# A change to a kernel

A Trainium2 kernel in Tile for eight cores. Each change is traced through the code before it is run; then its result is given, and at the end why.

## The kernel

This version passes the check below.

~~~python
import concourse.bass as bass
import concourse.tile as tile
from concourse import mybir
from concourse.kernels.custom_comms.mesh import tile_mesh_allgather_device
AF = mybir.ActivationFunctionType
ALU = mybir.AluOpType
AX = mybir.AxisListType
F32 = mybir.dt.float32
BF = mybir.dt.bfloat16
P = 128
C = 256
T = 512
H = 16
D = 16
E = 8
I = 352
CH = (0, 128, 224)
BIG = 4.0e6
CAP = 64
def input_shard_spec():
    ax = ("core_a", "core_b", "hbm")
    return {
        "x": (ax, None, None),
        "ctx_2048": (ax, None, None),
        "mask_Bx1x2048_fk1": (ax, None, None),
    }
def kernel(tc, ins, outs):
    nc = tc.nc
    x = ins["x"][0]
    ctx = ins["ctx_2048"][0]
    mask = ins["mask_Bx1x2048_fk1"][0]
    out = outs[0]
    from contextlib import ExitStack
    with ExitStack() as st:
        cst = st.enter_context(tc.sbuf_pool(name="cst", bufs=1))
        wp = st.enter_context(tc.sbuf_pool(name="wp", bufs=1))
        act = st.enter_context(tc.sbuf_pool(name="act", bufs=1))
        wk = st.enter_context(tc.sbuf_pool(name="wk", bufs=2))
        x_sb = act.tile([P, 2, T], BF, name="x_sb")
        c_sb = act.tile([P, 2, T], BF, name="c_sb")
        mT = cst.tile([P, 4], BF, name="mT")
        mTf = cst.tile([P, 4], F32, name="mTf")
        bqk = cst.tile([P, 2, 4], F32, name="bqk")
        bqkh = cst.tile([P, 2, 4], BF, name="bqkh")
        bvr = cst.tile([1, C], BF, name="bvr")
        ones = cst.tile([1, P], BF, name="ones")
        rw_sb = cst.tile([E, T], BF, name="rw_sb")
        wT = {n: wp.tile([P, 2, C], BF, name="wT" + n) for n in "kqv"}
        for k in range(2):
            nc.scalar.dma_start(out=x_sb[:, k, :], in_=x[k * P:(k + 1) * P, :])
        nc.scalar.dma_start(out=c_sb[:], in_=ctx.rearrange("(k p) t -> p k t", p=P))
        for n in "kqv":
            nc.sync.dma_start_transpose(out=wT[n][:], in_=ins["L0_xattn_W" + n][:, :])
        nc.vector.memset(bqkh[:], 0.0)
        nc.vector.memset(ones[:], 1.0)
        for n_i, n in enumerate(("L0_xattn_bk", "L0_xattn_bq")):
            src = ins[n].rearrange("(g j d) -> j d g", g=4, j=4)
            for j in range(4):
                nc.gpsimd.dma_start(out=bqkh[32 * j:32 * j + 16, n_i, :], in_=src[j])
        nc.gpsimd.dma_start(out=bvr[:], in_=ins["L0_xattn_bv"].rearrange("(o c) -> o c", o=1))
        nc.gpsimd.dma_start(out=mT[:], in_=mask.rearrange("o (k p) -> p (o k)", p=P))
        nc.gpsimd.dma_start(out=rw_sb[:], in_=ins["L0_ffn_router_w"][:, :])
        wg = [wp.tile([P, 4, 2 * I], BF, name=f"wg{p}") for p in range(4)] + [wp.tile([P, 4, I], BF, name="wg4")]
        wu = [wp.tile([P, 4, 2 * I], BF, name=f"wu{p}") for p in range(4)] + [wp.tile([P, 4, I], BF, name="wu4")]
        wd = [wp.tile([P, 3, 2 * T], BF, name=f"wd{p}") for p in range(4)] + [wp.tile([P, 3, T], BF, name="wd4")]
        def load_w(p):
            if p == 4:
                sg, su, sd = ins["L0_ffn_shared_gate"], ins["L0_ffn_shared_up"], ins["L0_ffn_shared_down"]
            else:
                sg, su = (ins[n][2 * p:2 * p + 2].rearrange("e i h -> (e i) h") for n in ("L0_ffn_w_gate", "L0_ffn_w_up"))
                sd = ins["L0_ffn_w_down"][2 * p:2 * p + 2].rearrange("e h i -> (e h) i")
            nc.sync.dma_start_transpose(out=wg[p][:], in_=sg[:, :])
            nc.sync.dma_start_transpose(out=wu[p][:], in_=su[:, :])
            nc.sync.dma_start_transpose(out=wd[p][:, 0:2, :], in_=sd[:, 0:256])
            nc.sync.dma_start_transpose(out=wd[p][:, 2:3, :], in_=sd[:, 224:352])
        for p in (4, 0, 1, 2, 3):
            load_w(p)
        ident = cst.tile([P, P], BF, name="ident")
        nc.gpsimd.memset(ident[:], 1.0)
        nc.gpsimd.affine_select(out=ident[:], in_=ident[:], pattern=[[-1, P]], base=0,
                                channel_multiplier=1, compare_op=ALU.is_equal, fill=0.0)
        ident32 = cst.tile([P, P], F32, name="ident32")
        triu = cst.tile([P, P], BF, name="triu")
        iot = cst.tile([P, E, CAP], BF, name="iot")
        nc.gpsimd.memset(ident32[:], 1.0)
        nc.gpsimd.affine_select(out=ident32[:], in_=ident32[:], pattern=[[-1, P]], base=0,
                                channel_multiplier=1, compare_op=ALU.is_equal, fill=0.0)
        nc.gpsimd.memset(triu[:], 1.0)
        nc.gpsimd.affine_select(out=triu[:], in_=triu[:], pattern=[[1, P]], base=0,
                                channel_multiplier=-1, compare_op=ALU.is_ge, fill=0.0)
        nc.gpsimd.iota(iot[:], pattern=[[0, E], [1, CAP]], base=1, channel_multiplier=0,
                       allow_small_or_imprecise_dtypes=True)
        wqp = wp.tile([P, 2, H, 32], BF, name="wqp")
        wkp = wp.tile([P, 2, H, 32], BF, name="wkp")
        nc.vector.memset(wkp[:], 0.0)
        nc.vector.memset(wqp[:], 0.0)
        nc.vector.tensor_copy(wkp[:, :, :, 0:16], wT["k"][:].rearrange("p k (h d) -> p k h d", d=D))
        nc.vector.tensor_copy(wqp[:, :, :, 0:16], wT["q"][:].rearrange("p k (h d) -> p k h d", d=D))
        qp = act.tile([P, 4, T], BF, name="qp")
        kp = act.tile([P, 4, T], BF, name="kp")
        va = act.tile([P, 4, H, 17], BF, name="va")
        qin = act.tile([P, 2, T], BF, name="qin")
        rwT = cst.tile([P, 4, E], F32, name="rwT")
        mhalf = cst.tile([P, 1], F32, name="mhalf")
        nc.gpsimd.memset(mhalf[:], -0.5)
        def layernorm(src, dst):
            s6 = wk.tile([P, 6], F32, name="s6")
            mv = wk.tile([P, 2], F32, name="mv")
            rs = wk.tile([P, 1], F32, name="rs")
            nc.vector.bn_stats(out=s6[:], in_=src)
            nc.vector.bn_aggr(out=mv[:], in_=s6[:])
            nc.vector.tensor_scalar(out=rs[:], in0=mv[:, 1:2], scalar1=1e-5, scalar2=None, op0=ALU.add)
            nc.gpsimd.tensor_tensor(out=rs[:], in0=rs[:], in1=mhalf[:], op=ALU.pow)
            nc.vector.tensor_scalar(out=dst, in0=src, scalar1=mv[:, 0:1], scalar2=rs[:], op0=ALU.subtract, op1=ALU.mult)
        for k in range(2):
            layernorm(x_sb[:, k, :], qin[:, k, :])
        nc.vector.tensor_copy(bqk[:], bqkh[:])
        nc.vector.tensor_copy(mTf[:], mT[:])
        ps_s = st.enter_context(tc.psum_pool(name="ps_s", bufs=5))
        ps_o = st.enter_context(tc.psum_pool(name="ps_o", bufs=1))
        ps_m = st.enter_context(tc.psum_pool(name="ps_m", bufs=2))
        def proj(wpad, n_i, src, dst, g):
            pt = ps_m.tile([P, T], F32, name="m")
            for k in range(2):
                nc.tensor.matmul(pt[:], lhsT=wpad[:, k, 4 * g:4 * g + 4, :].rearrange("p h d -> p (h d)"),
                                 rhs=src[:, k, :], start=(k == 0), stop=(k == 1))
            nc.vector.tensor_scalar(out=dst[:, g, :], in0=pt[:], scalar1=bqk[:, n_i, g:g + 1], scalar2=None, op0=ALU.add)
        def projk(g):
            proj(wkp, 0, c_sb, kp, g)
        def projq(g):
            proj(wqp, 1, qin, qp, g)
        def vproj(sc):
            pt = ps_m.tile([P, T], F32, name="m")
            for k in range(2):
                nc.tensor.matmul(pt[:, 0:C], lhsT=c_sb[:, k, sc * P:(sc + 1) * P], rhs=wT["v"][:, k, :],
                                 start=(k == 0), stop=False)
            nc.tensor.matmul(pt[:, 0:C], lhsT=ones[:], rhs=bvr[:], start=False, stop=True)
            nc.vector.tensor_scalar(out=va[:, sc, :, 0:16], in0=pt[:, 0:C].rearrange("p (h d) -> p h d", d=D),
                                    scalar1=mTf[:, sc:sc + 1], scalar2=None, op0=ALU.mult)
            nc.vector.tensor_copy(va[:, sc, :, 16:17], mT[:, sc:sc + 1].unsqueeze(2).to_broadcast([P, H, 1]))
        on = act.tile([P, 4, 2, P], F32, name="on")
        res = act.tile([P, 2, T], F32, name="res")
        osb = act.tile([P, 2, T], BF, name="osb")
        every = [act.tile([P, 8, T], BF, name=f"every{i}") for i in range(2)]
        pw = st.enter_context(tc.sbuf_pool(name="pw", bufs=3))
        pes, ots = {}, {}
        def scores(i):
            g, sc = divmod(i, 4)
            pe = pes[i] = pw.tile([P, 4, T], BF, name="pe")
            tiles = []
            for j in range(4):
                sps = ps_s.tile([P, T], F32, name="s")
                nc.tensor.matmul(sps[:], lhsT=kp[32 * j:32 * j + 32, g, sc * P:(sc + 1) * P],
                                 rhs=qp[32 * j:32 * j + 32, g, :], start=True, stop=True)
                nc.scalar.activation(out=pe[:, j, :], in_=sps[:], func=AF.Exp, scale=0.25)
        def av(i):
            g, sc = divmod(i, 4)
            if sc == 0:
                ots[g] = ps_o.tile([P, 4, 4, 17], F32, name="o")
            ot, pe = ots[g], pes.pop(i)
            for j in range(4):
                for t4 in range(4):
                    first = sc == 0 and j == 0 and t4 == 0
                    last = sc == 3 and j == 3 and t4 == 3
                    nc.tensor.matmul(ot[:, t4, j, :], lhsT=pe[:, j, t4 * P:(t4 + 1) * P],
                                     rhs=va[:, sc, 4 * g + j, :], start=first, stop=last, skip_group_check=True)
            if sc == 3:
                rc = wk.tile([P, 4, 4, 1], F32, name="rc")
                nc.vector.tensor_scalar(out=rc[:], in0=ot[:, :, :, 16:17], scalar1=1e-37, scalar2=None, op0=ALU.max)
                nc.vector.reciprocal(rc[:], rc[:])
                nc.vector.tensor_tensor(out=rc[:], in0=rc[:], in1=mT[:].unsqueeze(2).unsqueeze(3).to_broadcast([P, 4, 4, 1]), op=ALU.mult)
                tile_i, off = g // 2, (g % 2) * 64
                nc.vector.tensor_tensor(out=on[:, :, tile_i, off:off + 64].rearrange("p k (j d) -> p k j d", d=D),
                                        in0=ot[:, :, :, 0:16], in1=rc[:].to_broadcast([P, 4, 4, 16]), op=ALU.mult)
        KC = (P, 96, P)
        def ffn_tile(m):
            xa = ps_m.tile([P, T], F32, name="m")
            for t4 in range(4):
                nc.tensor.transpose(xa[:, t4 * P:(t4 + 1) * P], on[:, t4, m, :], ident32[:])
            yield
            x2 = wk.tile([P, T], F32, name="x2")
            nc.vector.tensor_tensor(out=x2[:], in0=xa[:], in1=x_sb[:, m, :], op=ALU.add)
            xn = wk.tile([P, T], F32, name="xn2")
            layernorm(x2[:], xn[:])
            xb = wk.tile([P, T], BF, name="xb")
            xtp = ps_m.tile([P, T], F32, name="m")
            for t4 in range(4):
                nc.tensor.transpose(xtp[:, t4 * P:(t4 + 1) * P], xn[:, t4 * P:(t4 + 1) * P], ident32[:])
            yield
            xT32 = wk.tile([P, 4, P], F32, name="xT32")
            xT = wk.tile([P, 4, P], BF, name="xT")
            nc.vector.tensor_copy(xT32[:], xtp[:].rearrange("p (k n) -> p k n", k=4))
            nc.scalar.copy(out=xT[:], in_=xtp[:].rearrange("p (k n) -> p k n", k=4))
            nc.vector.tensor_copy(xb[:], xn[:])
            lg = ps_m.tile([P, T], F32, name="m")
            for k in range(4):
                nc.tensor.matmul(lg[:, 0:E], lhsT=xT32[:, k, :], rhs=rwT[:, k, :], start=(k == 0), stop=(k == 3))
            yield
            mx = wk.tile([P, 8], F32, name="mx")
            nm = wk.tile([P, 1], F32, name="nm")
            lgs = wk.tile([P, E], F32, name="lgs")
            msk = wk.tile([P, E], BF, name="msk")
            pr = wk.tile([P, E], F32, name="pr")
            sm = wk.tile([P, 1], F32, name="sm")
            cbh = wk.tile([P, E], BF, name="cbh")
            posm = wk.tile([P, E], F32, name="posm")
            nc.vector.max(out=mx[:], in_=lg[:, 0:E])
            nc.vector.tensor_scalar(out=msk[:], in0=lg[:, 0:E], scalar1=mx[:, 1:2], scalar2=None, op0=ALU.is_ge)
            nc.vector.tensor_copy(lgs[:], lg[:, 0:E])
            pp = ps_m.tile([P, T], F32, name="m")
            nc.tensor.matmul(pp[:, 0:E], lhsT=triu[:], rhs=msk[:], start=True, stop=True)
            yield
            nc.vector.tensor_tensor(out=posm[:], in0=pp[:, 0:E], in1=msk[:], op=ALU.mult)
            oh = wk.tile([P, E, CAP], BF, name="oh")
            nc.vector.tensor_tensor(out=oh[:], in0=iot[:], in1=posm[:].unsqueeze(2).to_broadcast([P, E, CAP]), op=ALU.is_equal)
            xg = wk.tile([P, 4, E * CAP], BF, name="xg")
            for k in range(4):
                gx = ps_m.tile([P, T], F32, name="m")
                nc.tensor.matmul(gx[:], lhsT=xb[:, k * P:(k + 1) * P], rhs=oh[:].rearrange("p e c -> p (e c)"), start=True, stop=True)
                if k % 2:
                    nc.vector.tensor_copy(xg[:, k, :], gx[:])
                else:
                    nc.scalar.copy(out=xg[:, k, :], in_=gx[:])
                if k % 2:
                    yield
            gs = ps_m.tile([P, 3, P], F32, name="m")
            us = ps_m.tile([P, 3, P], F32, name="m")
            for dst, w in ((gs, wg[4]), (us, wu[4])):
                for j in range(3):
                    for k in range(4):
                        nc.tensor.matmul(dst[:, j, :], lhsT=w[:, k, CH[j]:CH[j] + P], rhs=xT[:, k, :],
                                         start=(k == 0), stop=(k == 3))
            yield
            ths = wk.tile([P, 3, P], F32, name="ths")
            nc.scalar.activation(out=ths[:], in_=gs[:], func=AF.Tanh, scale=0.5)
            hs = wk.tile([P, 3, P], BF, name="hs")
            nc.vector.scalar_tensor_tensor(out=hs[:], in0=ths[:], scalar=1.0, in1=us[:], op0=ALU.add, op1=ALU.mult)
            nc.vector.tensor_scalar(out=nm[:], in0=mx[:, 0:1], scalar1=-1.0, scalar2=None, op0=ALU.mult)
            nc.scalar.activation(out=pr[:], in_=lgs[:], func=AF.Exp, bias=nm[:], accum_out=sm[:])
            nc.vector.reciprocal(sm[:], sm[:])
            nc.vector.scalar_tensor_tensor(out=cbh[:], in0=pr[:], scalar=sm[:], in1=msk[:], op0=ALU.mult, op1=ALU.mult)
            ohc = wk.tile([P, E, CAP], BF, name="ohc")
            nc.vector.tensor_tensor(out=ohc[:], in0=oh[:], in1=cbh[:].unsqueeze(2).to_broadcast([P, E, CAP]), op=ALU.mult)
            otp = ps_m.tile([P, 4, P], BF, name="m")
            for p in range(4):
                nc.tensor.transpose(otp[:, p, :], ohc[:, 2 * p:2 * p + 2, :].rearrange("p e c -> p (e c)"), ident[:])
            yield
            ohT = wk.tile([P, 4, P], BF, name="ohT")
            nc.vector.tensor_copy(ohT[:], otp[:])
            ysb = wk.tile([P, 4, T], BF, name="ysb")
            for p in range(4):
                he = wk.tile([P, 2, 3, CAP], BF, name="he")
                for h in range(2):
                    e = 2 * p + h
                    gu = ps_m.tile([P, 2, 3, CAP], F32, name="m")
                    for w_i, w in enumerate((wg[p], wu[p])):
                        for j in range(3):
                            for k in range(4):
                                nc.tensor.matmul(gu[:, w_i, j, :], lhsT=w[:, k, h * I + CH[j]:h * I + CH[j] + P],
                                                 rhs=xg[:, k, e * CAP:(e + 1) * CAP], start=(k == 0), stop=(k == 3))
                    th = wk.tile([P, 3, CAP], F32, name="th")
                    nc.scalar.activation(out=th[:], in_=gu[:, 0], func=AF.Tanh, scale=0.5)
                    nc.vector.scalar_tensor_tensor(out=he[:, h], in0=th[:], scalar=1.0, in1=gu[:, 1], op0=ALU.add, op1=ALU.mult)
                    yield
                yp = ps_m.tile([P, T], F32, name="m")
                for j in range(3):
                    for h in range(2):
                        nc.tensor.matmul(yp[h * 64:h * 64 + 64, :], lhsT=he[0:KC[j], h, j, :],
                                         rhs=wd[p][0:KC[j], j, h * T:(h + 1) * T], start=(j == 0), stop=(j == 2))
                if p % 2:
                    nc.vector.tensor_copy(ysb[:, p, :], yp[:])
                else:
                    nc.scalar.copy(out=ysb[:, p, :], in_=yp[:])
                yield
            acc = ps_m.tile([P, T], F32, name="m")
            for j in range(3):
                nc.tensor.matmul(acc[:], lhsT=hs[0:KC[j], j, :], rhs=wd[4][0:KC[j], j, :], start=(j == 0), stop=False)
            for p in range(4):
                nc.tensor.matmul(acc[:], lhsT=ohT[:, p, :], rhs=ysb[:, p, :], start=False, stop=(p == 3))
            nc.gpsimd.tensor_tensor(out=res[:, m, :], in0=x2[:], in1=xn[:], op=ALU.add)
            nc.vector.scalar_tensor_tensor(out=osb[:, m, :], in0=acc[:], scalar=0.5, in1=res[:, m, :], op0=ALU.mult, op1=ALU.add)
        def send(m):
            tile_mesh_allgather_device(tc, every[m][:], osb[:, m, :], "R p f -> S p R f", replica_groups=[list(range(8))])
            nc.sync.dma_start(out=out[:, m * P:(m + 1) * P, :].rearrange("r p f -> p r f"), in_=every[m][:])
        def rwprep():
            rps = ps_m.tile([P, 4, E], BF, name="m")
            for k in range(4):
                nc.tensor.transpose(rps[:, k, :], rw_sb[:, k * P:(k + 1) * P], ident[0:E, 0:E])
            nc.vector.tensor_copy(rwT[:], rps[:])
        def step(gen, n=1):
            for _ in range(n):
                if next(gen, StopIteration) is StopIteration:
                    return False
            return True
        f0, f1 = ffn_tile(0), ffn_tile(1)
        fill = {0: [lambda: vproj(1), lambda: projk(1)], 1: [lambda: vproj(2), lambda: projq(1)],
                2: [lambda: vproj(3), lambda: projk(2)], 3: [lambda: projq(2)],
                4: [lambda: projk(3)], 5: [lambda: projq(3)], 6: [rwprep]}
        with tc.manual_schedule(engines={mybir.EngineType.PE}):
            projk(0)
            projq(0)
            scores(0)
            vproj(0)
            for i in range(16):
                if i < 15:
                    scores(i + 1)
                av(i)
                for fn in fill.get(i, ()):
                    fn()
                if i >= 8:
                    step(f0, 1)
            step(f0, 2)
            while True:
                a = step(f1)
                b = step(f0)
                if not a:
                    break
            while step(f0):
                pass
        send(0)
        send(1)
~~~

## The check

Each version is built for the chip and then run in the instruction-level simulator with its race detector on. The run must end, and the outputs must be finite and agree with the reference within bounds. A version can fail by a data race, a semaphore race, a deadlock, NaN or inf, wrong values, a read of memory that it has not written, or a refusal by the build. The simulator fills memory that was never written with NaN and refuses most reads of bytes that still belong to an earlier tile. Tile gives a tile its slot at its first write; tiles of one tag take their slots in the order in which the code first writes them, while other ready work may be reordered; a deadlock over slots is found when the kernel is built. The race detector takes semaphore waits and drains, with what follows from them, as order. Queue order serves between TensorE's matmuls and transposes, except in the row-tile case below; on another engine it does not order a compute instruction's write after an earlier compute instruction's read, whatever the distance. It also counts as data races, when nothing orders them, two engines on one PSUM bank and 32-partition quadrant, reads included; two matmuls from different row tiles of one tiling mode into one bank and quadrant; and two Pool instructions in which different Q7 cores both read or both write the same 16 partitions, the cores being counted from each operand's start partition. A wait on an engine's compute instruction covers its earlier compute instructions. Most reads of SBUF or PSUM bytes last written under another tensor's name are refused, padding included.

## Change 1, to the kernel above

~~~diff
--- before.py
+++ after.py
@@ -38,28 +38,23 @@
         wk = st.enter_context(tc.sbuf_pool(name="wk", bufs=2))
         x_sb = act.tile([P, 2, T], BF, name="x_sb")
         c_sb = act.tile([P, 2, T], BF, name="c_sb")
-        mT = cst.tile([P, 4], BF, name="mT")
-        mTf = cst.tile([P, 4], F32, name="mTf")
-        bqk = cst.tile([P, 2, 4], F32, name="bqk")
-        bqkh = cst.tile([P, 2, 4], BF, name="bqkh")
-        bvr = cst.tile([1, C], BF, name="bvr")
+        rows = cst.tile([1, 2 * C + C + T], BF, name="rows")
+        colf = cst.tile([P, 12], F32, name="colf")
+        browp = cst.tile([1, 2 * H, 32], BF, name="browp")
         ones = cst.tile([1, P], BF, name="ones")
         rw_sb = cst.tile([E, T], BF, name="rw_sb")
+        mhalf = cst.tile([P, 1], F32, name="mhalf")
         wT = {n: wp.tile([P, 2, C], BF, name="wT" + n) for n in "kqv"}
-        for k in range(2):
-            nc.scalar.dma_start(out=x_sb[:, k, :], in_=x[k * P:(k + 1) * P, :])
-        nc.scalar.dma_start(out=c_sb[:], in_=ctx.rearrange("(k p) t -> p k t", p=P))
-        for n in "kqv":
-            nc.sync.dma_start_transpose(out=wT[n][:], in_=ins["L0_xattn_W" + n][:, :])
-        nc.vector.memset(bqkh[:], 0.0)
-        nc.vector.memset(ones[:], 1.0)
-        for n_i, n in enumerate(("L0_xattn_bk", "L0_xattn_bq")):
-            src = ins[n].rearrange("(g j d) -> j d g", g=4, j=4)
-            for j in range(4):
-                nc.gpsimd.dma_start(out=bqkh[32 * j:32 * j + 16, n_i, :], in_=src[j])
-        nc.gpsimd.dma_start(out=bvr[:], in_=ins["L0_xattn_bv"].rearrange("(o c) -> o c", o=1))
-        nc.gpsimd.dma_start(out=mT[:], in_=mask.rearrange("o (k p) -> p (o k)", p=P))
-        nc.gpsimd.dma_start(out=rw_sb[:], in_=ins["L0_ffn_router_w"][:, :])
+        wqp = wp.tile([P, 2, H, 32], BF, name="wqp")
+        wkp = wp.tile([P, 2, H, 32], BF, name="wkp")
+        qp = act.tile([P, 4, T], BF, name="qp")
+        kp = act.tile([P, 4, T], BF, name="kp")
+        va = act.tile([P, 4, H, 17], BF, name="va")
+        qin = act.tile([P, 2, T], BF, name="qin")
+        rwT = cst.tile([P, 4, E], BF, name="rwT")
+        bvr = rows[:, 2 * C:3 * C]
+        mrow = rows[:, 3 * C:3 * C + T]
+        mTf = colf[:, 8:12]
         wg = [wp.tile([P, 4, 2 * I], BF, name=f"wg{p}") for p in range(4)] + [wp.tile([P, 4, I], BF, name="wg4")]
         wu = [wp.tile([P, 4, 2 * I], BF, name=f"wu{p}") for p in range(4)] + [wp.tile([P, 4, I], BF, name="wu4")]
         wd = [wp.tile([P, 3, 2 * T], BF, name=f"wd{p}") for p in range(4)] + [wp.tile([P, 3, T], BF, name="wd4")]
@@ -73,36 +68,6 @@
             nc.sync.dma_start_transpose(out=wu[p][:], in_=su[:, :])
             nc.sync.dma_start_transpose(out=wd[p][:, 0:2, :], in_=sd[:, 0:256])
             nc.sync.dma_start_transpose(out=wd[p][:, 2:3, :], in_=sd[:, 224:352])
-        for p in (4, 0, 1, 2, 3):
-            load_w(p)
-        ident = cst.tile([P, P], BF, name="ident")
-        nc.gpsimd.memset(ident[:], 1.0)
-        nc.gpsimd.affine_select(out=ident[:], in_=ident[:], pattern=[[-1, P]], base=0,
-                                channel_multiplier=1, compare_op=ALU.is_equal, fill=0.0)
-        ident32 = cst.tile([P, P], F32, name="ident32")
-        triu = cst.tile([P, P], BF, name="triu")
-        iot = cst.tile([P, E, CAP], BF, name="iot")
-        nc.gpsimd.memset(ident32[:], 1.0)
-        nc.gpsimd.affine_select(out=ident32[:], in_=ident32[:], pattern=[[-1, P]], base=0,
-                                channel_multiplier=1, compare_op=ALU.is_equal, fill=0.0)
-        nc.gpsimd.memset(triu[:], 1.0)
-        nc.gpsimd.affine_select(out=triu[:], in_=triu[:], pattern=[[1, P]], base=0,
-                                channel_multiplier=-1, compare_op=ALU.is_ge, fill=0.0)
-        nc.gpsimd.iota(iot[:], pattern=[[0, E], [1, CAP]], base=1, channel_multiplier=0,
-                       allow_small_or_imprecise_dtypes=True)
-        wqp = wp.tile([P, 2, H, 32], BF, name="wqp")
-        wkp = wp.tile([P, 2, H, 32], BF, name="wkp")
-        nc.vector.memset(wkp[:], 0.0)
-        nc.vector.memset(wqp[:], 0.0)
-        nc.vector.tensor_copy(wkp[:, :, :, 0:16], wT["k"][:].rearrange("p k (h d) -> p k h d", d=D))
-        nc.vector.tensor_copy(wqp[:, :, :, 0:16], wT["q"][:].rearrange("p k (h d) -> p k h d", d=D))
-        qp = act.tile([P, 4, T], BF, name="qp")
-        kp = act.tile([P, 4, T], BF, name="kp")
-        va = act.tile([P, 4, H, 17], BF, name="va")
-        qin = act.tile([P, 2, T], BF, name="qin")
-        rwT = cst.tile([P, 4, E], F32, name="rwT")
-        mhalf = cst.tile([P, 1], F32, name="mhalf")
-        nc.gpsimd.memset(mhalf[:], -0.5)
         def layernorm(src, dst):
             s6 = wk.tile([P, 6], F32, name="s6")
             mv = wk.tile([P, 2], F32, name="mv")
@@ -112,19 +77,71 @@
             nc.vector.tensor_scalar(out=rs[:], in0=mv[:, 1:2], scalar1=1e-5, scalar2=None, op0=ALU.add)
             nc.gpsimd.tensor_tensor(out=rs[:], in0=rs[:], in1=mhalf[:], op=ALU.pow)
             nc.vector.tensor_scalar(out=dst, in0=src, scalar1=mv[:, 0:1], scalar2=rs[:], op0=ALU.subtract, op1=ALU.mult)
+        order = st.enter_context(tc.manual_schedule(engines={mybir.EngineType.PE, mybir.EngineType.Pool, mybir.EngineType.SP}))
+        nc.sync.dma_start(out=x_sb[:], in_=x.rearrange("(k p) t -> p k t", p=P))
+        nc.scalar.dma_start(out=c_sb[:], in_=ctx.rearrange("(k p) t -> p k t", p=P))
+        for n in "kqv":
+            nc.sync.dma_start_transpose(out=wT[n][:], in_=ins["L0_xattn_W" + n][:, :])
+        nc.scalar.dma_start(out=rw_sb[:], in_=ins["L0_ffn_router_w"][:, :])
+        for p in (4, 0, 1, 2, 3):
+            load_w(p)
+        nc.gpsimd.dma_start(out=rows[:, 0:C], in_=ins["L0_xattn_bk"].rearrange("(o c) -> o c", o=1))
+        nc.gpsimd.dma_start(out=rows[:, C:2 * C], in_=ins["L0_xattn_bq"].rearrange("(o c) -> o c", o=1))
+        nc.gpsimd.dma_start(out=mrow, in_=mask[:, :])
+        nc.gpsimd.dma_start(out=bvr, in_=ins["L0_xattn_bv"].rearrange("(o c) -> o c", o=1))
+        nc.gpsimd.memset(mhalf[:], -0.5)
+        nc.gpsimd.memset(wqp[:], 0.0)
+        nc.vector.memset(browp[:], 0.0)
+        nc.vector.memset(ones[:], 1.0)
+        nc.vector.memset(wkp[:], 0.0)
+        nc.vector.tensor_copy(wkp[:, :, :, 0:16], wT["k"][:].rearrange("p k (h d) -> p k h d", d=D))
+        nc.vector.tensor_copy(browp[:, :, 0:16], rows[:, 0:2 * C].rearrange("p (h d) -> p h d", d=D))
         for k in range(2):
             layernorm(x_sb[:, k, :], qin[:, k, :])
-        nc.vector.tensor_copy(bqk[:], bqkh[:])
-        nc.vector.tensor_copy(mTf[:], mT[:])
+        nc.vector.tensor_copy(wqp[:, :, :, 0:16], wT["q"][:].rearrange("p k (h d) -> p k h d", d=D))
+        ident = cst.tile([P, P], BF, name="ident")
+        ident32 = cst.tile([P, P], F32, name="ident32")
+        triu = cst.tile([P, P], BF, name="triu")
+        iot = cst.tile([P, E, CAP], BF, name="iot")
+        nc.gpsimd.memset(ident[:], 1.0)
+        nc.gpsimd.affine_select(out=ident[:], in_=ident[:], pattern=[[-1, P]], base=0,
+                                channel_multiplier=1, compare_op=ALU.is_equal, fill=0.0)
+        nc.gpsimd.memset(ident32[:], 1.0)
+        nc.gpsimd.affine_select(out=ident32[:], in_=ident32[:], pattern=[[-1, P]], base=0,
+                                channel_multiplier=1, compare_op=ALU.is_equal, fill=0.0)
+        nc.gpsimd.memset(triu[:], 1.0)
+        nc.gpsimd.affine_select(out=triu[:], in_=triu[:], pattern=[[1, P]], base=0,
+                                channel_multiplier=-1, compare_op=ALU.is_ge, fill=0.0)
+        nc.gpsimd.iota(iot[:], pattern=[[0, E], [1, CAP]], base=1, channel_multiplier=0,
+                       allow_small_or_imprecise_dtypes=True)
         ps_s = st.enter_context(tc.psum_pool(name="ps_s", bufs=5))
         ps_o = st.enter_context(tc.psum_pool(name="ps_o", bufs=1))
         ps_m = st.enter_context(tc.psum_pool(name="ps_m", bufs=2))
+        tail = [0, 0]
+        def mt(shape, dt):
+            if not tail[0]:
+                return ps_m.tile(shape, dt, name="m")
+            tail[1] += 1
+            return ps_s.tile(shape, dt, name="s") if tail[1] % 7 < 5 else ps_m.tile(shape, dt, name="m")
+        def evac(out, in_, n):
+            if tail[0] and n % 2 == 0:
+                nc.scalar.copy(out=out, in_=in_)
+            else:
+                nc.vector.tensor_copy(out, in_)
+        def cols():
+            pt = ps_m.tile([P, T], F32, name="m")
+            for n in range(8):
+                nc.tensor.matmul(pt[:, n:n + 1], lhsT=browp[:, 4 * n:4 * n + 4, :].rearrange("p h d -> p (h d)"), rhs=ones[:, 0:1],
+                                 start=True, stop=True)
+            for n in range(4):
+                nc.tensor.matmul(pt[:, 8 + n:9 + n], lhsT=mrow[:, n * P:(n + 1) * P], rhs=ones[:, 0:1], start=True, stop=True)
+            nc.vector.tensor_copy(colf[:], pt[:, 0:12])
         def proj(wpad, n_i, src, dst, g):
             pt = ps_m.tile([P, T], F32, name="m")
             for k in range(2):
                 nc.tensor.matmul(pt[:], lhsT=wpad[:, k, 4 * g:4 * g + 4, :].rearrange("p h d -> p (h d)"),
                                  rhs=src[:, k, :], start=(k == 0), stop=(k == 1))
-            nc.vector.tensor_scalar(out=dst[:, g, :], in0=pt[:], scalar1=bqk[:, n_i, g:g + 1], scalar2=None, op0=ALU.add)
+            nc.vector.tensor_scalar(out=dst[:, g, :], in0=pt[:], scalar1=colf[:, 4 * n_i + g:4 * n_i + g + 1], scalar2=None, op0=ALU.add)
         def projk(g):
             proj(wkp, 0, c_sb, kp, g)
         def projq(g):
@@ -134,10 +151,10 @@
             for k in range(2):
                 nc.tensor.matmul(pt[:, 0:C], lhsT=c_sb[:, k, sc * P:(sc + 1) * P], rhs=wT["v"][:, k, :],
                                  start=(k == 0), stop=False)
-            nc.tensor.matmul(pt[:, 0:C], lhsT=ones[:], rhs=bvr[:], start=False, stop=True)
+            nc.tensor.matmul(pt[:, 0:C], lhsT=ones[:], rhs=bvr, start=False, stop=True)
             nc.vector.tensor_scalar(out=va[:, sc, :, 0:16], in0=pt[:, 0:C].rearrange("p (h d) -> p h d", d=D),
                                     scalar1=mTf[:, sc:sc + 1], scalar2=None, op0=ALU.mult)
-            nc.vector.tensor_copy(va[:, sc, :, 16:17], mT[:, sc:sc + 1].unsqueeze(2).to_broadcast([P, H, 1]))
+            nc.vector.tensor_copy(va[:, sc, :, 16:17], mTf[:, sc:sc + 1].unsqueeze(2).to_broadcast([P, H, 1]))
         on = act.tile([P, 4, 2, P], F32, name="on")
         res = act.tile([P, 2, T], F32, name="res")
         osb = act.tile([P, 2, T], BF, name="osb")
@@ -168,34 +185,35 @@
                 rc = wk.tile([P, 4, 4, 1], F32, name="rc")
                 nc.vector.tensor_scalar(out=rc[:], in0=ot[:, :, :, 16:17], scalar1=1e-37, scalar2=None, op0=ALU.max)
                 nc.vector.reciprocal(rc[:], rc[:])
-                nc.vector.tensor_tensor(out=rc[:], in0=rc[:], in1=mT[:].unsqueeze(2).unsqueeze(3).to_broadcast([P, 4, 4, 1]), op=ALU.mult)
+                nc.vector.tensor_tensor(out=rc[:], in0=rc[:], in1=mTf.unsqueeze(2).unsqueeze(3).to_broadcast([P, 4, 4, 1]), op=ALU.mult)
                 tile_i, off = g // 2, (g % 2) * 64
                 nc.vector.tensor_tensor(out=on[:, :, tile_i, off:off + 64].rearrange("p k (j d) -> p k j d", d=D),
                                         in0=ot[:, :, :, 0:16], in1=rc[:].to_broadcast([P, 4, 4, 16]), op=ALU.mult)
         KC = (P, 96, P)
         def ffn_tile(m):
-            xa = ps_m.tile([P, T], F32, name="m")
+            xa = mt([P, T], F32)
             for t4 in range(4):
                 nc.tensor.transpose(xa[:, t4 * P:(t4 + 1) * P], on[:, t4, m, :], ident32[:])
-            yield
             x2 = wk.tile([P, T], F32, name="x2")
             nc.vector.tensor_tensor(out=x2[:], in0=xa[:], in1=x_sb[:, m, :], op=ALU.add)
             xn = wk.tile([P, T], F32, name="xn2")
             layernorm(x2[:], xn[:])
-            xb = wk.tile([P, T], BF, name="xb")
-            xtp = ps_m.tile([P, T], F32, name="m")
-            for t4 in range(4):
-                nc.tensor.transpose(xtp[:, t4 * P:(t4 + 1) * P], xn[:, t4 * P:(t4 + 1) * P], ident32[:])
-            yield
-            xT32 = wk.tile([P, 4, P], F32, name="xT32")
-            xT = wk.tile([P, 4, P], BF, name="xT")
-            nc.vector.tensor_copy(xT32[:], xtp[:].rearrange("p (k n) -> p k n", k=4))
-            nc.scalar.copy(out=xT[:], in_=xtp[:].rearrange("p (k n) -> p k n", k=4))
-            nc.vector.tensor_copy(xb[:], xn[:])
-            lg = ps_m.tile([P, T], F32, name="m")
-            for k in range(4):
-                nc.tensor.matmul(lg[:, 0:E], lhsT=xT32[:, k, :], rhs=rwT[:, k, :], start=(k == 0), stop=(k == 3))
-            yield
+            xb = wk.tile([P, 2, T], BF, name="xb")
+            nc.vector.tensor_copy(xb[:, 0, :], xn[:])
+            nc.vector.tensor_tensor(out=xb[:, 1, :], in0=xn[:], in1=xb[:, 0, :], op=ALU.subtract)
+            nc.gpsimd.tensor_tensor(out=res[:, m, :], in0=x2[:], in1=xn[:], op=ALU.add)
+            yield
+            xtp = mt([P, 2, 4, P], BF)
+            xT = wk.tile([P, 2, 4, P], BF, name="xT")
+            for h in range(2):
+                for t4 in range(4):
+                    nc.tensor.transpose(xtp[:, h, t4, :], xb[:, h, t4 * P:(t4 + 1) * P], ident[:])
+            for h in range(2):
+                evac(xT[:, h], xtp[:, h], h)
+            yield
+            lg = mt([P, T], F32)
+            for k in range(8):
+                nc.tensor.matmul(lg[:, 0:E], lhsT=xT[:, k // 4, k % 4, :], rhs=rwT[:, k % 4, :], start=(k == 0), stop=(k == 7))
             mx = wk.tile([P, 8], F32, name="mx")
             nm = wk.tile([P, 1], F32, name="nm")
             lgs = wk.tile([P, E], F32, name="lgs")
@@ -203,82 +221,85 @@
             pr = wk.tile([P, E], F32, name="pr")
             sm = wk.tile([P, 1], F32, name="sm")
             cbh = wk.tile([P, E], BF, name="cbh")
-            posm = wk.tile([P, E], F32, name="posm")
+            posm = wk.tile([P, E], BF, name="posm")
             nc.vector.max(out=mx[:], in_=lg[:, 0:E])
             nc.vector.tensor_scalar(out=msk[:], in0=lg[:, 0:E], scalar1=mx[:, 1:2], scalar2=None, op0=ALU.is_ge)
             nc.vector.tensor_copy(lgs[:], lg[:, 0:E])
-            pp = ps_m.tile([P, T], F32, name="m")
+            yield
+            gs = mt([P, 3, P], F32)
+            us = mt([P, 3, P], F32)
+            def shared(dst, w):
+                for j in range(3):
+                    for k in range(4):
+                        nc.tensor.matmul(dst[:, j, :], lhsT=w[:, k, CH[j]:CH[j] + P], rhs=xT[:, 0, k, :],
+                                         start=(k == 0), stop=(k == 3))
+            shared(gs, wg[4])
+            ths = wk.tile([P, 3, P], F32, name="ths")
+            nc.scalar.activation(out=ths[:], in_=gs[:], func=AF.Tanh, scale=0.5)
+            yield
+            shared(us, wu[4])
+            hs = wk.tile([P, 3, P], BF, name="hs")
+            nc.vector.scalar_tensor_tensor(out=hs[:], in0=ths[:], scalar=1.0, in1=us[:], op0=ALU.add, op1=ALU.mult)
+            yield
+            pp = mt([P, T], F32)
             nc.tensor.matmul(pp[:, 0:E], lhsT=triu[:], rhs=msk[:], start=True, stop=True)
-            yield
             nc.vector.tensor_tensor(out=posm[:], in0=pp[:, 0:E], in1=msk[:], op=ALU.mult)
             oh = wk.tile([P, E, CAP], BF, name="oh")
             nc.vector.tensor_tensor(out=oh[:], in0=iot[:], in1=posm[:].unsqueeze(2).to_broadcast([P, E, CAP]), op=ALU.is_equal)
+            yield
             xg = wk.tile([P, 4, E * CAP], BF, name="xg")
             for k in range(4):
-                gx = ps_m.tile([P, T], F32, name="m")
-                nc.tensor.matmul(gx[:], lhsT=xb[:, k * P:(k + 1) * P], rhs=oh[:].rearrange("p e c -> p (e c)"), start=True, stop=True)
-                if k % 2:
-                    nc.vector.tensor_copy(xg[:, k, :], gx[:])
-                else:
-                    nc.scalar.copy(out=xg[:, k, :], in_=gx[:])
+                gx = mt([P, T], F32)
+                nc.tensor.matmul(gx[:], lhsT=xb[:, 0, k * P:(k + 1) * P], rhs=oh[:].rearrange("p e c -> p (e c)"), start=True, stop=True)
+                evac(xg[:, k, :], gx[:], k)
                 if k % 2:
                     yield
-            gs = ps_m.tile([P, 3, P], F32, name="m")
-            us = ps_m.tile([P, 3, P], F32, name="m")
-            for dst, w in ((gs, wg[4]), (us, wu[4])):
-                for j in range(3):
-                    for k in range(4):
-                        nc.tensor.matmul(dst[:, j, :], lhsT=w[:, k, CH[j]:CH[j] + P], rhs=xT[:, k, :],
-                                         start=(k == 0), stop=(k == 3))
-            yield
-            ths = wk.tile([P, 3, P], F32, name="ths")
-            nc.scalar.activation(out=ths[:], in_=gs[:], func=AF.Tanh, scale=0.5)
-            hs = wk.tile([P, 3, P], BF, name="hs")
-            nc.vector.scalar_tensor_tensor(out=hs[:], in0=ths[:], scalar=1.0, in1=us[:], op0=ALU.add, op1=ALU.mult)
             nc.vector.tensor_scalar(out=nm[:], in0=mx[:, 0:1], scalar1=-1.0, scalar2=None, op0=ALU.mult)
             nc.scalar.activation(out=pr[:], in_=lgs[:], func=AF.Exp, bias=nm[:], accum_out=sm[:])
             nc.vector.reciprocal(sm[:], sm[:])
             nc.vector.scalar_tensor_tensor(out=cbh[:], in0=pr[:], scalar=sm[:], in1=msk[:], op0=ALU.mult, op1=ALU.mult)
             ohc = wk.tile([P, E, CAP], BF, name="ohc")
             nc.vector.tensor_tensor(out=ohc[:], in0=oh[:], in1=cbh[:].unsqueeze(2).to_broadcast([P, E, CAP]), op=ALU.mult)
-            otp = ps_m.tile([P, 4, P], BF, name="m")
-            for p in range(4):
-                nc.tensor.transpose(otp[:, p, :], ohc[:, 2 * p:2 * p + 2, :].rearrange("p e c -> p (e c)"), ident[:])
-            yield
+            ysb = wk.tile([P, 4, T], BF, name="ysb")
             ohT = wk.tile([P, 4, P], BF, name="ohT")
-            nc.vector.tensor_copy(ohT[:], otp[:])
-            ysb = wk.tile([P, 4, T], BF, name="ysb")
-            for p in range(4):
-                he = wk.tile([P, 2, 3, CAP], BF, name="he")
-                for h in range(2):
-                    e = 2 * p + h
-                    gu = ps_m.tile([P, 2, 3, CAP], F32, name="m")
-                    for w_i, w in enumerate((wg[p], wu[p])):
-                        for j in range(3):
-                            for k in range(4):
-                                nc.tensor.matmul(gu[:, w_i, j, :], lhsT=w[:, k, h * I + CH[j]:h * I + CH[j] + P],
-                                                 rhs=xg[:, k, e * CAP:(e + 1) * CAP], start=(k == 0), stop=(k == 3))
-                    th = wk.tile([P, 3, CAP], F32, name="th")
-                    nc.scalar.activation(out=th[:], in_=gu[:, 0], func=AF.Tanh, scale=0.5)
-                    nc.vector.scalar_tensor_tensor(out=he[:, h], in0=th[:], scalar=1.0, in1=gu[:, 1], op0=ALU.add, op1=ALU.mult)
-                    yield
-                yp = ps_m.tile([P, T], F32, name="m")
+            he = {}
+            def down(p):
+                yp = mt([P, T], F32)
                 for j in range(3):
                     for h in range(2):
-                        nc.tensor.matmul(yp[h * 64:h * 64 + 64, :], lhsT=he[0:KC[j], h, j, :],
+                        nc.tensor.matmul(yp[h * 64:h * 64 + 64, :], lhsT=he[p][0:KC[j], h, j, :],
                                          rhs=wd[p][0:KC[j], j, h * T:(h + 1) * T], start=(j == 0), stop=(j == 2))
-                if p % 2:
-                    nc.vector.tensor_copy(ysb[:, p, :], yp[:])
-                else:
-                    nc.scalar.copy(out=ysb[:, p, :], in_=yp[:])
+                evac(ysb[:, p, :], yp[:], p)
+            for e in range(E):
+                p, h = divmod(e, 2)
+                if h == 0:
+                    he[p] = wk.tile([P, 2, 3, CAP], BF, name="he")
+                gu = mt([P, 2, 3, CAP], F32)
+                for w_i, w in enumerate((wg[p], wu[p])):
+                    for j in range(3):
+                        for k in range(4):
+                            nc.tensor.matmul(gu[:, w_i, j, :], lhsT=w[:, k, h * I + CH[j]:h * I + CH[j] + P],
+                                             rhs=xg[:, k, e * CAP:(e + 1) * CAP], start=(k == 0), stop=(k == 3))
+                th = wk.tile([P, 3, CAP], F32, name="th")
+                nc.scalar.activation(out=th[:], in_=gu[:, 0], func=AF.Tanh, scale=0.5)
+                nc.vector.scalar_tensor_tensor(out=he[p][:, h], in0=th[:], scalar=1.0, in1=gu[:, 1], op0=ALU.add, op1=ALU.mult)
                 yield
-            acc = ps_m.tile([P, T], F32, name="m")
+                if e == 0:
+                    otp = mt([P, 4, P], BF)
+                    for p4 in range(4):
+                        nc.tensor.transpose(otp[:, p4, :], ohc[:, 2 * p4:2 * p4 + 2, :].rearrange("p e c -> p (e c)"), ident[:])
+                    nc.vector.tensor_copy(ohT[:], otp[:])
+                if e >= 2 and h == 0:
+                    down(p - 1)
+            down(3)
+            yield
+            acc = mt([P, T], F32)
             for j in range(3):
                 nc.tensor.matmul(acc[:], lhsT=hs[0:KC[j], j, :], rhs=wd[4][0:KC[j], j, :], start=(j == 0), stop=False)
             for p in range(4):
                 nc.tensor.matmul(acc[:], lhsT=ohT[:, p, :], rhs=ysb[:, p, :], start=False, stop=(p == 3))
-            nc.gpsimd.tensor_tensor(out=res[:, m, :], in0=x2[:], in1=xn[:], op=ALU.add)
             nc.vector.scalar_tensor_tensor(out=osb[:, m, :], in0=acc[:], scalar=0.5, in1=res[:, m, :], op0=ALU.mult, op1=ALU.add)
+            yield
         def send(m):
             tile_mesh_allgather_device(tc, every[m][:], osb[:, m, :], "R p f -> S p R f", replica_groups=[list(range(8))])
             nc.sync.dma_start(out=out[:, m * P:(m + 1) * P, :].rearrange("r p f -> p r f"), in_=every[m][:])
@@ -287,35 +308,33 @@
             for k in range(4):
                 nc.tensor.transpose(rps[:, k, :], rw_sb[:, k * P:(k + 1) * P], ident[0:E, 0:E])
             nc.vector.tensor_copy(rwT[:], rps[:])
-        def step(gen, n=1):
+        f0, f1 = ffn_tile(0), ffn_tile(1)
+        def step(f, n=1):
             for _ in range(n):
-                if next(gen, StopIteration) is StopIteration:
-                    return False
-            return True
-        f0, f1 = ffn_tile(0), ffn_tile(1)
+                next(f, None)
         fill = {0: [lambda: vproj(1), lambda: projk(1)], 1: [lambda: vproj(2), lambda: projq(1)],
                 2: [lambda: vproj(3), lambda: projk(2)], 3: [lambda: projq(2)],
                 4: [lambda: projk(3)], 5: [lambda: projq(3)], 6: [rwprep]}
-        with tc.manual_schedule(engines={mybir.EngineType.PE}):
-            projk(0)
-            projq(0)
-            scores(0)
-            vproj(0)
-            for i in range(16):
-                if i < 15:
-                    scores(i + 1)
-                av(i)
-                for fn in fill.get(i, ()):
-                    fn()
-                if i >= 8:
-                    step(f0, 1)
-            step(f0, 2)
-            while True:
-                a = step(f1)
-                b = step(f0)
-                if not a:
-                    break
-            while step(f0):
-                pass
+        pre = {8: 1, 10: 1, 11: 0}
+        post = {9: 1, 10: 1, 11: 2, 12: 2, 13: 2, 14: 2, 15: 2}
+        cols()
+        projk(0)
+        projq(0)
+        scores(0)
+        vproj(0)
+        for i in range(16):
+            if i < 15:
+                scores(i + 1)
+            step(f0, pre.get(i, 0))
+            av(i)
+            for fn in fill.get(i, ()):
+                fn()
+            step(f0, post.get(i, 0))
+        tail[0] = 1
+        for n0, n1 in ((1, 1), (1, 1), (1, 1), (1, 1), (1, 1), (0, 6), (0, 1), (0, 4), (2, 1), (3, 6)):
+            step(f0, n0)
+            step(f1, n1)
+        step(f0, 30)
+        step(f1, 30)
         send(0)
         send(1)
~~~

### Trace

1. Hunks in order.
 - Hunk 1 replaces `mT`, `mTf`, `bqk`, `bqkh`, `bvr` by `rows` [1,1280] BF, `colf` [P,12] F32 and `browp` [1,32,32] BF. `bvr`, `mrow`, `mTf` become views, and `rwT` becomes BF.
 - Hunks 2 and 3 move the loads and constants under one `manual_schedule` over PE, Pool and SP. `x_sb` loads in one SP DMA, `rw_sb` loads from `nc.scalar`, and the `wqp` memset moves to Pool.
 - The PSUM part adds `mt` (tag `m`, or `s` in the tail), `evac` and `cols`; `proj` and `vproj` read `colf`.
 - `ffn_tile` uses a bf16 high/low pair `xb` [P,2,T], transposes it in BF, sums the router over 8 matmuls, moves the shared expert earlier, and delays `down(p)`.
 - The driver gets new `pre`, `post` and tail counts.

2. Do the bias columns land right? `rows[:, 0:C]` holds bk and `rows[:, C:2*C]` holds bq. `browp[:, :, 0:16]` spreads 32 heads after `nc.vector.memset(browp[:], 0.0)`. For n=0, `browp[:, 0:4, :]` is [1,128], so `pt[32j+d, 0]` = bk[16j+d]. For n=4 heads 16 to 19 give bq group 0, and for n=7 heads 28 to 31 give bq group 3. `proj` reads `colf[:, 4 * n_i + g:4 * n_i + g + 1]`: keys at 0 to 3, queries at 4 to 7. This agrees with the old 32j+d layout.

3. The mask: `mrow` is columns 768 to 1279. For n=3, `mrow[:, 384:512]` puts mask[384+p] in column 11. `mTf = colf[:, 8:12]` is the old (k p) order, and all twelve columns are written before `colf` copies them. Each matmul has `start=True`, which clears written-bits in the bank but not data. No column accumulates a second term, so the earlier columns survive. K=1, all from partition 0, is one row tile.

4. Does moving `rw_sb` to `nc.scalar` need a cast? The Trainium skill's DMA page ties casts to GpSimd, and the dtype of `L0_ffn_router_w` is not printed. The old code loaded bias and mask into BF tiles and then copied them to F32, which it would not need for F32 sources. `x` and `ctx` already come by `nc.scalar` into BF, and the projection weights go through the 2-byte transpose. The printed lines point to bf16 throughout; a small doubt remains.

5. Startup order. Pool issues four DMAs, `mhalf`, `wqp`, then the two `pow` instructions, then the constants. Each `pow` waits on VectorE's `rs`, which needs `x_sb` from SP; nothing there waits for a later Pool instruction. `wqp` is zeroed on Pool before VectorE's copy in program order, and Tile adds that semaphore. `ident` is first read by `rwprep` at i=6 and `ident32` at i=8, with both written earlier. SP's loads wait on no compute, and only SP transposes.

6. The segments of `ffn_tile`, by yield: 1 xa; 2 xtp; 3 lg; 4 gs; 5 us; 6 pp; 7 and 8 gx; 9 e=0; 10 otp and e=1; 11 e=2; 12 `down(0)` and e=3; 13 e=4; 14 `down(1)` and e=5; 15 e=6; 16 `down(2)` and e=7; 17 `down(3)`; 18 acc.
 Main loop counts: i=8 runs 1, i=9 runs 2, i=10 runs 3 and 4, i=11 runs 5 and 6, i=12 runs 7 and 8, i=13 runs 9 and 10, i=14 runs 11 and 12, i=15 runs 13 and 14. f0 enters the tail with 14 done. Segment 1 reads `on` of tile 0, finished at av(7). `rwT` at segment 3 follows `rwprep`.

7. Can tag `he`, with 2 slots, deadlock? One generator now holds two: he[1] is first written at e=2 before `down(0)`. he[2] at e=4 follows `down(0)` in segment 12, and he[3] at e=6 follows `down(1)` in segment 14. An overlap with f1 would need more slots. Tail: five (1,1) pairs take f0 through 15, 16, 17, 18 and the end while f1 runs 1 to 5. Then (0,6) runs f1 6 to 11, so f1's he[0] in segment 9 comes after f0's `down(2)` and `down(3)`. The counts close this question.

8. f1 continues with (0,1) at 12, (0,4) at 13 to 16, (2,1) at 17 and (3,6) at 18 and the end. f0's extra `next(f, None)` calls do nothing. Both `osb` halves are written before `send`.

9. PSUM slots: 5 `s`, 1 `o` and 2 `m` make 8 banks. Does any `mt` tile stay live over a yield? gs is read by the Tanh in its segment, us by `hs`, lg by max, msk and lgs, gu by `th` and `he`, and yp by `evac`. None does. In each case the release needs only earlier PE work, so PE's fixed order never waits on itself. Alternating `s` and `m` by `tail[1] % 7` keeps that. xtp is 2·4·128·2 = 2048 bytes, exactly one bank.

10. Is there a bank conflict in xtp? In the tail `evac(xT[:, h], xtp[:, h], h)` sends h=0 to ScalarE and h=1 to VectorE, both reading one bank over all quadrants. The Trainium skill's PSUM page says even two reads collide. Tile, however, tracks by bank within a tensor and serialises two engines on it, so a semaphore lies between the two reads. For gu, ScalarE reads `gu[:, 0]` and the VectorE instruction needs `th`, so those are ordered by data too.

11. BF transposes: outputs have unit step and even runs of 128, at aligned starts, so pairs land properly. ScalarE and VectorE may read bf16 in PSUM. `rps` has runs of 8.

12. Numerics. xb[:,1] = xn − bf16(xn) leaves about 16 bits of xn. The logits sum k//4 = 0 and 1 against the same `rwT[:, k % 4]`, eight matmuls in one group from k==0 to k==7, into fp32. `rwT` in BF is no loss, since it was transposed from BF. Router flips need gaps around 1e-5, rarer than those from the bf16 attention upstream. `posm` in BF holds at most 128, which is exact. `iot` holds 1 to 64, and 0 never matches.

13. Other wk tags (`x2`, `xn2`, `xb`, `xT`, `xg`, `oh`, `ysb`) are used once per generator with two buffers. `th` is used one at a time. `down` takes its own `p`: after e=2 p is 1, giving `down(0)`; after e=6, `down(2)`. `res` moves to segment 1 on Pool, after `xn`, and its reader comes at segment 18.

14. Space: wp 85,504, act 43,136, pw 12,288, wk about 47,000 and cst about 9,000 bytes make near 197,000 of 212,992. That is not near the limit.

15. The allgather now lies within the manual schedule of Pool and SP. Its lines are not printed. In program order each send follows its `osb`, and each SP store its `every`.

16. Weighing: no fault is found. The riskiest new access is the split read of one xtp bank by two engines, which Tile's bank-level dependency closes. The new `he` lifetime is closed by the tail counts. What remains open is the unseen allgather under manual order and the router dtype. The forecast is a pass.

Verdict before the run: it passes the check (chance of passing: 80 in 100).

### Result

The version passed the check.

## Why change 1 passed

A near version read memory that it had not written, or went out of bounds:

~~~text
concourse.bass_interp.WorkerFailure: Worker process crashed during simulation: 1 (exit code 1), 2 (exit code 1), 3 (exit code 1), 4 (exit code 1), 5 (exit code 1), 6 (exit code 1), 7 (exit code 1), 8 (exit code 1)
Worker 1 raised RuntimeError: Attempt to read data for sbuf tensor colf_109 (id: 9) accessed memory that's uninitialized
(The other workers' errors are in this exception's `raised`, and on stderr.)
~~~

From that version to this one:

~~~diff
--- before.py
+++ after.py
@@ -318,6 +318,6 @@
         pre = {8: 1, 10: 1, 11: 0}
         post = {9: 1, 10: 1, 11: 2, 12: 2, 13: 2, 14: 2, 15: 2}
+        cols()
         projk(0)
-        cols()
         projq(0)
         scores(0)
~~~

The weak point is `colf`. The old `bqk` and `mT` were filled before any `proj` was traced: `mT` by DMA, `bqk` by a copy of the loaded `bqkh`. Now both the biases and the mask exist as per-partition columns only after `cols()` runs twelve one-column matmuls and `nc.vector.tensor_copy(colf[:], pt[:, 0:12])`.

The first reader is the `tensor_scalar` in `projk(0)`, which takes `colf[:, 4 * n_i + g:4 * n_i + g + 1]`, column 0. The driver's `cols()` directly before `projk(0)` puts the writer first in program order. Tile therefore records a read after write and makes the read wait for the copy. Later readers (`projq`, `vproj`, `av`) follow too.

The near version called `projk(0)` first. When that read was traced, nothing had written `colf`, so there was no producer to wait for; the later copy could only be ordered after the read. Every worker stopped, and worker 1 reported `colf_109` "accessed memory that's uninitialized". The message does not name the reader, but `projk(0)` is the only call that the diff moves `cols()` across, and no earlier line reads `colf`.

The deciding rule comes from the code's trace order, with Tile's dependencies tracked by access history and the check's rule on unwritten memory: a dependency reaches back only to writes already traced. The version was not run on a chip.

The trace in hindsight. The forecast was right, but the deciding point was only half closed. Step 3 says "all twelve columns are written before `colf` copies them", which is true, and step 2 names `proj` as reader. Neither sets `cols()` against the first call, `projk(0)`.

Step 14 is false on one figure: "cst about 9,000 bytes"; the printed tiles sum to 8,052 before padding. The total "near 197,000" carries the same error and comes to about 196,000. The conclusion on space stands.

The segment counts (18, with 14 done before the tail) recount correctly. Step 4 guessed the router dtype, step 12 the size of router gaps, and step 15 rested on the left-out allgather; the pass settles these for the check. Step 10 rests on Tile's same-bank serialisation, consistent with the clean run.

To carry over. When a constant that was loaded by DMA becomes a value computed by a helper, find the first traced reader of its tile and check that the helper's call stands before it; a tracked dependency reaches only writers already traced.
